# A change to a kernel

A Trainium2 kernel in raw Bass. Each change is traced through the code before it is run; then its result is given, and at the end why.

## The inputs

From the reference program:

~~~python
kernel_name = 'mk_xattn_seq_d4_seqx_r8_687a22'
~~~

The reference program's inputs, by name, type and shape:

~~~text
x: float32 [4, 256, 256]
ctx_2048: float32 [4, 64, 256]
mask_BxS2_ik0: int32 [4, 64]
mask_BxS2_bf1: bool [4, 64]
L0_xattn_q_w: float32 [256, 256]
L0_xattn_q_b: float32 [256]
L0_xattn_kv_w: float32 [256, 512]
L0_xattn_kv_b: float32 [512]
L0_xattn_out_w: float32 [256, 256]
L0_xattn_out_b: float32 [256]
L0_xattn_postnorm_w: float32 [256]
L0_xattn_mlp_w1: float32 [256, 1024]
L0_xattn_mlp_b1: float32 [1024]
L0_xattn_mlp_w2: float32 [1024, 256]
L0_xattn_mlp_b2: float32 [256]
L1_xattn_ln1_scale: float32 [256]
L1_xattn_ln1_offset: float32 [256]
L1_xattn_wq1: float32 [256, 2048]
L1_xattn_bq1: float32 [2048]
L1_xattn_wk1: float32 [256, 2048]
L1_xattn_bk1: float32 [2048]
L1_xattn_wv1: float32 [256, 2048]
L1_xattn_bv1: float32 [2048]
L1_xattn_wo1: float32 [2048, 256]
L1_xattn_bo1: float32 [256]
L1_xattn_bias_k1: float32 [1, 1, 16, 128]
L1_xattn_bias_v1: float32 [1, 1, 16, 128]
L1_xattn_ln2_scale: float32 [256]
L1_xattn_ln2_offset: float32 [256]
L1_xattn_wq2: float32 [256, 2048]
L1_xattn_bq2: float32 [2048]
L1_xattn_wk2: float32 [256, 2048]
L1_xattn_bk2: float32 [2048]
L1_xattn_wv2: float32 [256, 2048]
L1_xattn_bv2: float32 [2048]
L1_xattn_wo2: float32 [2048, 256]
L1_xattn_bo2: float32 [256]
L1_xattn_bias_k2: float32 [1, 1, 16, 128]
L1_xattn_bias_v2: float32 [1, 1, 16, 128]
L1_xattn_ln_mlp_scale: float32 [256]
L1_xattn_ln_mlp_offset: float32 [256]
L1_xattn_w_fc1: float32 [256, 1024]
L1_xattn_b_fc1: float32 [1024]
L1_xattn_w_fc2: float32 [1024, 256]
L1_xattn_b_fc2: float32 [256]
L2_xattn_ln1_w: float32 [256]
L2_xattn_ln1_b: float32 [256]
L2_xattn_q_w: float32 [256, 256]
L2_xattn_q_b: float32 [256]
L2_xattn_k_w: float32 [256, 256]
L2_xattn_k_b: float32 [256]
L2_xattn_v_w: float32 [256, 256]
L2_xattn_v_b: float32 [256]
L2_xattn_cproj_w: float32 [256, 256]
L2_xattn_cproj_b: float32 [256]
L2_xattn_ln2_w: float32 [256]
L2_xattn_ln2_b: float32 [256]
L2_xattn_fc_w: float32 [256, 1024]
L2_xattn_fc_b: float32 [1024]
L2_xattn_proj_w: float32 [1024, 256]
L2_xattn_proj_b: float32 [256]
L3_xattn_ln1_scale: float32 [256]
L3_xattn_ln1_offset: float32 [256]
L3_xattn_wq1: float32 [256, 2048]
L3_xattn_bq1: float32 [2048]
L3_xattn_wk1: float32 [256, 2048]
L3_xattn_bk1: float32 [2048]
L3_xattn_wv1: float32 [256, 2048]
L3_xattn_bv1: float32 [2048]
L3_xattn_wo1: float32 [2048, 256]
L3_xattn_bo1: float32 [256]
L3_xattn_bias_k1: float32 [1, 1, 16, 128]
L3_xattn_bias_v1: float32 [1, 1, 16, 128]
L3_xattn_ln2_scale: float32 [256]
L3_xattn_ln2_offset: float32 [256]
L3_xattn_wq2: float32 [256, 2048]
L3_xattn_bq2: float32 [2048]
L3_xattn_wk2: float32 [256, 2048]
L3_xattn_bk2: float32 [2048]
L3_xattn_wv2: float32 [256, 2048]
L3_xattn_bv2: float32 [2048]
L3_xattn_wo2: float32 [2048, 256]
L3_xattn_bo2: float32 [256]
L3_xattn_bias_k2: float32 [1, 1, 16, 128]
L3_xattn_bias_v2: float32 [1, 1, 16, 128]
L3_xattn_ln_mlp_scale: float32 [256]
L3_xattn_ln_mlp_offset: float32 [256]
L3_xattn_w_fc1: float32 [256, 1024]
L3_xattn_b_fc1: float32 [1024]
L3_xattn_w_fc2: float32 [1024, 256]
L3_xattn_b_fc2: float32 [256]
~~~

## The kernel

This version passes the check below. Parts that the changes do not touch are left out, as marked.

~~~python
import numpy as np
from contextlib import ExitStack
import concourse.bass as bass
from concourse import mybir
F32 = mybir.dt.float32
F32R = mybir.dt.float32r
I32 = mybir.dt.int32
U8 = mybir.dt.uint8
ACT = mybir.ActivationFunctionType
ALU = mybir.AluOpType
AX = mybir.AxisListType
P = 128
D = 256
DH = D // P
B = 4
S = 256
C = 64
# ... lines 18 to 23 left out
F = 1024
FT = F // P
# ... lines 26 to 32 left out
COLS = {}
# ... lines 34 to 59 left out
def rows_before(phase):
    n = 0
    for name, k in UPDATES:
        if name == phase:
            return n
        n += k
    return n
# ... lines 67 to 73 left out
def build(nc, t):
    ctx = ExitStack()
    with ctx:
        def sb(name, shape, dt=F32):
            return ctx.enter_context(nc.sbuf_tensor(name, shape, dt))
# ... lines 79 to 94 left out
        def overlay(name, shape, dt):
            with nc.sbuf_tensor(name, shape, dt) as tile:
                return tile
        arena_r = overlay("arena_r", [P, 16384], F32R)
# ... lines 99 to 110 left out
        first_r = overlay("first_r", [P, 2 * 4 * KEYS0], F32R)
        late_slots = overlay("late_slots", [P, 2 * 4 * KEYS0 + 3 * VT0 * P], F32)
# ... lines 113 to 127 left out
        bo = sb("bo", [1, 5, D])
        first_q = overlay("first_q", [P, 2 * 4 * 2 * S], F32R)
        Q0 = first_q[:, :].rearrange("p (m j e n) -> p m j e n", m=2, j=4, e=2)
        ring = sb("ring", [P, RING, WIDTH])
        wp2 = ring[:, 0:2, 0:4 * D]
# ... lines 133 to 142 stand in the diff
        hL = overlay("hL", [P, 2, DH, 2 * P], F32R)
        hT = sb("hT", [P, 2, DH, 2 * P])
        hH = sb("hH", [P, 2, DH, 2 * P], F32R)
        stat = sb("stat", [P, 2, 2, 6])
        mv = sb("mv", [P, 2, 2, 2])
# ... lines 148 to 154 left out
        def pT0(n):
# ... lines 156 to 160 left out
            at = 2 * 4 * KEYS0 + (k - 5) * VT0 * P
            return late_slots[:, at:at + VT0 * P]
# ... lines 163 to 170 left out
        hid = arena[:, 0:4096].rearrange("p (k f n) -> p k f n", k=2, f=FT)
        hidL = arena_r[:, 0:4096].rearrange("p (k f n) -> p k f n", k=2, f=FT)
        hidH = arena_r[:, 5632:9728].rearrange("p (k f n) -> p k f n", k=2, f=FT)
        ps = ctx.enter_context(nc.psum_tensor("ps", [P, 8, 512], F32))
# ... lines 175 to 247 left out
        rows_done = sem("rows_done")
# ... lines 249 to 257 left out
        hm_ready = sem("hm_ready")
        hH_step = sem("hH_step")
        hs_ready = sem("hs_ready")
        w_step = sem("w_step")
        w_split = sem("w_split")
        hidL_ready = sem("hidL_ready")
        f1_ps = sem("f1_ps")
        hid_ready = sem("hid_ready")
        f2_ps = sem("f2_ps")
        dve_step = sem("dve_step")
        def col(name, i=0, n=1):
            at = COLS[name][0] + i
            return cols[:, at:at + n]
# ... lines 271 to 273 left out
            if b == 0 and l > 0:
                bank, half = (((0, 4, 5, 6) if l == 2 else (0, 1, 2, 5))[f // 2], f % 2)
            else:
                bank, half = f // 2, f % 2
            return ps[:, bank, half * 256:(half + 1) * 256]
# ... lines 279 to 285 stand in the diff
            return n // 16, 4 * (n // 8 % 2) + n % 4, n // 4 % 2
        def base0_out(t):
            bank = 7 - t if t < 4 else 7
            return ps[:, bank, 0:S] if t % 2 else ps[:, bank, 0:KEYS0]
        def v0_out(b, j):
# ... lines 291 to 296 stand in the diff
        def _(sp):
            sp.dma_start(w0, t["w0"]).then_inc(in_base, 16)
            sp.dma_start(kinT[:, :, 0, :], t["kinT"][:, :, 0, :]).then_inc(in_base, 16)
            sp.dma_start(cols[:, :], t["cols"]).then_inc(in_vec, 16)
            sp.dma_start(mask_i[:, :], t["mask_i"]).then_inc(in_vec, 16)
# ... lines 302 to 304 left out
            def load_mlp(l):
                if l > 0:
                    sp.wait_ge(rows_done, rows_before(f"M{l - 1}") + B)
# ... lines 308 to 319 left out
            def spread0(b, m):
                q = 2 * b + m
                for w, (spare, at) in enumerate(((spare_k, slice(0, KEYS0)), (spare_q, slice(KEYS0, KEYS0 + S)))):
                    sp.wait_ge(hl_ready, 2 * q + w + 1)
                    sp.dma_start(spare[b, m].rearrange("c p n -> p c n"), HL[:, m, :, at].bitcast(F32))\
# ... lines 325 to 334 left out
                for block, part in enumerate((0, 1, 0)):
                    sp.dma_start(K0[32 * block:32 * block + 32, m, :, :].bitcast(F32),
                                 spare_k[b, m, part].rearrange("(j q) n -> q j n", j=4)).then_inc(in_k0[m], 16)
                sp.wait_ge(hl_out[1], 16 * (q + 1))
                for block, part in enumerate((0, 0, 1)):
                    for e in range(2):
                        at = 32 * block + 16 * e
                        sp.dma_start(Q0[at:at + 16, m, :, e, :].bitcast(F32),
# ... lines 343 to 369 left out
            sp.wait_ge(rows_done, rows_before("M1"))
            sp.dma_start(ctxD, t["ctxD"]).then_inc(in_l2, 16)
            load_mlp(2)
            sp.wait_ge(rows_done, rows_before("M2"))
# ... lines 374 to 376 left out
            for b in range(B):
                sp.wait_ge(rows_done, rows_before("M3") + b + 1)
# ... lines 379 to 381 left out
        def _(pool):
# ... lines 383 to 399 left out
            def add_row(dst, n, name):
                g.tensor_tensor(dst[:, n, :], x[:, n, :], brow[:, ROWS.index(name), :], ALU.add).then_inc(xb_ready, 1)
            pool.wait_ge(in_vec, 64)
            def keys(a, heads):
                scale, shift = lnb[:, a % 2, 0, 0:D], lnb[:, a % 2, 1, 0:D]
                for h in heads:
                    n = a * H + h
                    k = n % 2
                    if h == 0:
                        pool.wait_ge(in_ln, 16 * (a + 1))
                        g.tensor_tensor(shift, shift, scale, ALU.subtract).then_inc(g_ready, 1)
# ... lines 411 to 419 left out
                    else:
                        pool.wait_ge(vacc_ready, n)
                        g.tensor_tensor(vacc[:, :], vacc[:, :], vpart[:, k, :], ALU.add).then_inc(vacc_ready, 1)
            def split_weights(l, j):
                c, high = j // 2, j % 2 == 0
                part = slice(c % 2 * 512, c % 2 * 512 + 512)
                two = slice(2 * (c - 4), 2 * (c - 4) + 2)
                w = w1[:, c // 2, part] if c < 4 else w2[:, two, :]
                wH = w1H[:, c // 2, part] if c < 4 else w2H[:, two, :]
                wL = w1L[:, c // 2, part] if c < 4 else w2L[:, two, :]
# ... lines 430 to 435 left out
                else:
                    pool.wait_ge(w_step, 8 * l + c + 1)
                    g.tensor_tensor(wL, w, wH.bitcast(F32), ALU.subtract).then_inc(w_split, 1)
            def power(phase, i, width):
                n, k = norms_before(phase) + i, i % 2
                pool.wait_ge(var_ready, n + 1)
                g.tensor_tensor(rstd[:, k, 0:width], var[:, k, 0:width], neg_half[:, 0:width], ALU.pow)\
                    .then_inc(rstd_ready, 1)
            for n in range(TILES * PAIRS):
# ... lines 445 to 454 left out
                if n in (53, 55):
                    power("M0", (n - 53) // 2, 2)
            def first_norms(a):
                power(f"T{a}", 0, 1)
                power(f"T{a}", 1, 1)
            def tokens(a):
                for n in range(TILES):
                    k = n % 2
                    if n + 3 < TILES:
                        power(f"T{a}", n + 3, 1)
# ... lines 465 to 467 left out
                    g.tensor_tensor(x[:, n, :], x[:, n, :], crow[:, :], ALU.add).then_inc(xb_ready, 1)
                    pool.wait_ge(rinv_ready, 8 * a + n + 1)
                    pm = prob[:, k, 0:HALF].rearrange("p (h c) -> p h c", c=C)
                    g.tensor_tensor(pm, pm, rinv[:, k, 0:H // 2].unsqueeze(2).broadcast_to([P, H // 2, C]), ALU.mult)\
                        .then_inc(p_ready, 1)
                    if a % 2 == 1:
                        split_weights(a, 2 * n)
                        split_weights(a, 2 * n + 1)
# ... lines 476 to 491 stand in the diff
                        pool.wait_ge(rows_done, rows_before("M1"))
                        g.memset(arena[:, 9728:12800], 0.0).then_inc(kc_clear, 1)
            pool.wait_ge(xb_ready, TILES)
            mlp_rows(0, "L0_mlp_b2")
            first_norms(0)
            keys(0, range(2))
            power("T0", 2, 1)
# ... lines 499 to 502 left out
            power("T1", 2, 1)
# ... lines 504 to 506 left out
            power("L2", 0, 1)
            power("L2", 1, 1)
            for n in range(TILES):
                if n + 2 < TILES:
                    power("L2", n + 2, 1)
# ... lines 512 to 516 left out
            power("M2", 0, 2)
            power("M2", 1, 2)
# ... lines 519 to 521 left out
            power("T2", 2, 1)
# ... lines 523 to 526 left out
            power("T3", 2, 1)
# ... lines 528 to 530 left out
        @block.tensor
        def _(pe):
            mm = nc.tensor.matmul
            def project():
                for n, (kind, i) in enumerate(JOBS):
# ... lines 536 to 538 left out
                    if kind == "kc":
                        for d in range(DH):
                            mm(o[:, 0:B * C], wp2[:, d, 512 + i * P:512 + (i + 1) * P], ctxT[:, 0, d, :],
                               start=(d == 0), stop=False)
                        mm(o[:, 0:B * C], e16q[:, :], mask2[:, :], start=False, stop=True).then_inc(proj_ps, 1)
                    else:
                        for d in range(DH):
                            mm(o[:, 0:D], ctxD[:, d, i, :], vw2[:, 0, d, :], start=(d == 0), stop=False)
                        mm(o[:, 0:D], ones[0:1, :], bo[:, 4, :], start=False, stop=True).then_inc(proj_ps, 1)
            def turn_m(l, b):
                n, k = l * B + b, b % 2
                pe.wait_ge(zm_ready, n + 1)
                if b >= 1:
                    pe.wait_ge(hm_ready, n)
                for d in range(DH):
                    for u in range(2):
                        at = d * 256 + u * P
                        last = nc.tensor.transpose(ps[:, turn_bank(l, b), at:at + P],
                                                   z[:, k, u, d * P:(d + 1) * P], ident[:, :])
                last.then_inc(zmT_ps, 1)
            def up(l, b, fs):
                n, k = l * B + b, b % 2
                if fs[0] == 0:
                    pe.wait_ge(hs_ready, n + 1)
                    if b == 0:
# ... lines 564 to 570 stand in the diff
                        mm(o, w1H[:, d, block], hH[:, k, d, :], start=(d == 0), stop=False)
# ... lines 572 to 594 stand in the diff
                def base(t):
                    b, m, w = t // 4, t // 2 % 2, t % 2
                    if t == 1:
                        pe.wait_ge(w0_scaled, 1)
                    for d in range(DH):
                        last = mm(base0_out(t), w0[:, w, d, m * P:(m + 1) * P], kinT[:, d, b, C * w:KEYS0],
                                  start=(d == 0), stop=(d == 1))
                    last.then_inc(base_ps, 1)
                def values_of(b, j):
                    o = v0_out(b, j)
                    if j < 2:
                        for v in range(2):
                            for d in range(DH):
                                at = C * j + v * P
                                last = mm(o[:, v * P:(v + 1) * P], kinT[:, d, b, at:at + P], vw0[:, d, :, j, :],
                                          start=(d == 0), stop=(d == 1))
                    else:
                        for d in range(DH):
                            mm(o[0:C, 0:P], kinT[:, d, b, S:KEYS0], vw0[:, d, :, 0, :], start=(d == 0), stop=(d == 1))
                            last = mm(o[C:P, 0:P], kinT[:, d, b, 0:C], vw0[:, d, :, 1, :], start=(d == 0), stop=(d == 1))
                    last.then_inc(v0_ps, 1)
                def scores(n):
# ... lines 617 to 627 left out
                    for e in range(2):
                        last = mm(ps[:, 2 * (n % 2) + e, 0:KEYS0], Q0[0:97, m, j, e, u * P:(u + 1) * P],
# ... lines 630 to 641 left out
                def values(n):
# ... lines 643 to 647 left out
                    for c in range(VT0):
                        for i in range(n, n + 4):
                            b, r, u = step0(i)
                            at = slice(32 * (r % 4), 32 * (r % 4) + 32)
                            last = mm(ps[at, 6, u * P:(u + 1) * P], V0[:, b, c, r, :], pT0(i)[:, c * P:(c + 1) * P],
                                      start=(c == 0), stop=(c == VT0 - 1))
                    last.then_inc(pv0_ps, 1)
                def output(g):
# ... lines 656 to 659 left out
                    for d in range(DH):
                        last = mm(ps[:, bank, 256:512], oT0[:, g // 2 % 2, g % 2, d, :], ow0[:, d, :],
                                  start=(d == 0), stop=(d == 1))
                    last.then_inc(o_ps, 1)
                def aside(step, b):
# ... lines 665 to 677 left out
                    elif step == 6 and b >= 1:
                        pe.wait_ge(rows_done, 2 * (b - 1) + 1)
                        output(2 * (b - 1) + 1)
                    elif step == 8 and more:
                        if b >= 1:
                            pe.wait_ge(rows_done, 2 * b)
# ... lines 684 to 721 left out
                pe.wait_ge(hm_ready, 2)
                output(TILES - 1)
            def heads_kv(a, h):
                n = a * H + h
                k, w = n % 2, ring[:, n % RING, :]
                pe.wait_ge(in_ring[n % RING], 16 * (n // RING + 1))
                if h >= 2:
                    pe.wait_ge(k_rest, n - 1)
                    pe.wait_ge(v_ready, n - 1)
                for d in range(DH):
                    mm(ps[:, k, 0:B * C], w[:, d * P:(d + 1) * P], ctxT[:, 0, d, :], start=(d == 0), stop=(d == 1))
                for d in range(DH):
                    last = mm(ps[:, k, 256:512], w[:, 256 + d * P:256 + (d + 1) * P], ctxT[:, h % 2, d, :],
                              start=(d == 0), stop=(d == 1))
                last.then_inc(kv_ps, 1)
            def turn_z(tile, n):
                k, at = tile % 2, 256 if tile == 1 else 0
# ... lines 739 to 745 left out
            def keys(a, seq):
                l, i = ATTN[a]
                def products(h):
# ... lines 749 to 760 left out
                    if h == 0:
                        pe.wait_ge(rows_done, rows_before(f"T{a}"))
# ... lines 763 to 776 left out
            def tokens(a, seq):
                base = seq * TILES
                pe.wait_ge(a_act, H * (a + 1))
                def constant_row():
                    pe.wait_ge(vacc_ready, H * (a + 1))
                    mm(ps[:, 6, 0:D], ones[:, :], vacc[:, :], start=True, stop=False)
                    mm(ps[:, 6, 0:D], ones[0:1, :], bo[:, a, :], start=False, stop=True).then_inc(crow_ps, 1)
# ... lines 784 to 809 left out
                def output(g):
# ... lines 811 to 814 left out
                    else:
                        pe.wait_ge(rows_done, rows_before(f"T{a}") + g)
# ... lines 817 to 849 left out
            def attend2(seq):
                base = seq * TILES
                pe.wait_ge(rows_done, rows_before("L2"))
# ... lines 853 to 856 left out
                def queries(g):
# ... lines 858 to 860 left out
                    for m in range(4):
                        for d in range(DH):
                            last = mm(ps[:, 4, m * P:(m + 1) * P], wp2[:, d, m * P:(m + 1) * P], hT[:, g % 2, d, 0:P],
                                      start=(d == 0), stop=(d == 1))
                    last.then_inc(q_ps, 1)
                def scores(g):
# ... lines 867 to 870 left out
                    for m in range(4):
                        for s in range(2):
                            at = slice(C * s, C * s + C)
                            last = mm(ps[:, s, m * P:(m + 1) * P], qT2[at, k, m, :], KC[at, m, b, :], start=True, stop=True)
# ... lines 875 to 883 left out
                def values(g):
# ... lines 885 to 888 left out
                    for s in range(2):
                        for w in range(2):
                            for m in range(4):
                                c = 4 * s + m
                                at = slice(32 * m, 32 * m + 32)
                                what = VC[:, b, c, :, :].rearrange("p e c -> p (e c)") if w == 0 else sums_of[:, :]
                                last = mm(ps[at, 2, w * D + s * P:w * D + (s + 1) * P], what, pT[:, k, c, :],
                                          start=True, stop=True)
                    last.then_inc(pv_ps, 1)
                def output(g):
                    pe.wait_ge(oT_ready, g + 1)
                    if g >= 1:
                        pe.wait_ge(rows_done, rows_before("L2") + g)
                    for d in range(DH):
                        last = mm(ps[:, 3, 0:D], oT[:, g % 2, d, :], vw2[:, 1, d, :], start=(d == 0), stop=(d == 1))
# ... lines 904 to 915 left out
                for i in range(TILES + 2):
# ... lines 917 to 926 left out
                    if i == TILES - 1:
                        turn_m(2, 0)
                    elif i == TILES:
                        turn_m(2, 1)
                        pe.wait_ge(s_used, base + TILES)
                        up(2, 0, range(0, 4))
                    if 1 <= i <= TILES:
                        values(i - 1)
                    if i == TILES + 1:
# ... lines 936 to 956 stand in the diff
            keys(0, 0)
            tokens(0, 0)
            keys(1, 1)
            tokens(1, 1)
            mlp(1)
# ... lines 962 to 968 left out
        def job_out(eng, copy, n):
            kind, i = JOBS[n]
            o = ps[:, n % 7, :]
            if kind == "kc":
                c = COLS["L2_k_b"][0] + i
                for j in range(4):
                    at = slice(32 * j, 32 * j + 32)
                    last = copy(KC[at, i, :, j % 2 * C:(j % 2 + 1) * C], o[at, 0:B * C].rearrange("p (b n) -> p b n", b=B),
                                cols[at, c:c + 1])
# ... lines 978 to 981 left out
        @block.scalar
        def _(act):
            a_ = nc.scalar.activation
            def copy(out, in_, bias):
                if bias is None:
                    return a_(out, in_, ACT.Copy)
                return a_(out, in_, ACT.Identity, bias=bias)
            act.wait_ge(pool_set, 1)
            a_(mx2[:, 0, 0:1], ones[:, 0:1], ACT.Exp)
            act.wait_ge(in_vec, 64)
            def base0(t):
                m, w = t // 2 % 2, t % 2
                b, at = t // 4, slice(KEYS0, KEYS0 + S) if w else slice(0, KEYS0)
# ... lines 995 to 999 left out
                a_(HL[:, m, 0, at], base0_out(t), ACT.Identity,
                   bias=qb0[:, m:m + 1] if w else col("L0_k_b", m)).then_inc(base_copied, 1)
            def values_of0(b, j):
                act.wait_ge(v0_ps, 3 * b + max(j, 1) + 1)
                o = v0_out(b, j)
                if j < 2:
                    last = a_(V0[:, b, 3 * j:3 * j + 2, :, HD * j:HD * j + HD],
                              o.rearrange("p (t r c) -> p t r c", t=2, r=PAIRS), ACT.Copy)
                else:
                    a_(V0[0:C, b, 2, :, 0:HD], o[0:C, 0:P].rearrange("p (r c) -> p r c", r=PAIRS), ACT.Copy)
                    last = a_(V0[C:P, b, 2, :, HD:2 * HD], o[C:P, 0:P].rearrange("p (r c) -> p r c", r=PAIRS), ACT.Copy)
                last.then_inc(v0_ready, 1)
            def exp0(n):
# ... lines 1013 to 1017 left out
                for e in range(2):
                    last = a_(prob0[:, n % 4, e * KEYS0:(e + 1) * KEYS0], ps[:, 2 * (n % 2) + e, 0:KEYS0], ACT.Exp,
                              bias=nb[:, n % 2, e:e + 1], scale=-1.0, accum_out=sm[:, n % 2, e:e + 1])
                last.then_inc(p0_ready, 1)
            def values0(half):
# ... lines 1023 to 1026 left out
                a_(oT0[:, b % 2, :, d, :], ps[:, 6, 0:2 * P].rearrange("p (u n) -> p u n", u=2), ACT.Identity,
                   bias=col("L0_v_b", d)).then_inc(o0_ready, 1)
            MLP = (("L0_postnorm_w", "zero", "L0_mlp_b1", ACT.Gelu_apprx_tanh),
# ... lines 1030 to 1032 left out
            def turned_m(l, b):
                n, k = l * B + b, b % 2
                scale, offset, _, _ = MLP[l]
                act.wait_ge(zmT_ps, n + 1)
                for dst in (hT, hH):
                    for d in range(DH):
                        last = a_(dst[:, k, d, :], ps[:, turn_bank(l, b), d * 256:(d + 1) * 256], ACT.Identity,
# ... lines 1040 to 1054 stand in the diff
            act.wait_ge(consts_ready, 1)
            for j in range(3):
                values_of0(0, j)
            for i in range(N + 4):
                step, b = i % 16, i // 16
                if i < N:
                    exp0(i)
                if b + 1 < B:
                    if step in (0, 2, 8, 10):
                        base0(4 * (b + 1) + (0, 2, 8, 10).index(step))
                    elif step == 12:
                        values_of0(b + 1, 0)
                        values_of0(b + 1, 1)
                    elif step == 14:
                        values_of0(b + 1, 2)
                if i == N - 1:
                    turned_m(0, 0)
                elif i == N + 1:
                    gelus(0, 0, range(0, 4))
                    turned_m(0, 1)
                elif i == N + 2:
                    gelus(0, 0, range(4, FT))
                if i >= 11 and i % 8 == 3:
                    values0(i // 8 - 1)
            def plus_one(n):
                at = 256 if n % TILES == 1 else 0
                act.wait_ge(zT_ps, n + (2 if n % TILES == 0 else 1))
                a_(hT[:, n % 2, :, 0:P], ps[:, 7, at:at + D].rearrange("p (d n) -> p d n", d=DH), ACT.Identity,
                   bias=ones[:, 0:1]).then_inc(h_ready, 1)
            def scaled(n, scale, offset, bank=7):
                k = n % 2
                act.wait_ge(zT_ps, n + 1)
                for d in range(DH):
                    last = a_(hT[:, k, d, 0:P], ps[:, bank, d * P:(d + 1) * P], ACT.Identity,
# ... lines 1089 to 1098 stand in the diff
                    act.wait_ge(kvd_ready, 1)
                for step in range(H + 1):
                    n = a * H + step
                    k = n % 2
                    if step < H:
# ... lines 1104 to 1106 left out
                        a_(KT[:, k, 0, :], ps[:, k, 0:B * C], ACT.Identity, bias=kvd[:, 0, n:n + 1]).then_inc(k_ready, 1)
                        if n >= 2:
                            act.wait_ge(vw_ps, n - 1)
                        a_(VT[:, k, :], ps[:, k, 256:512], ACT.Identity, bias=kvd[:, 1, n:n + 1]).then_inc(v_ready, 1)
                        if n >= 2:
                            act.wait_ge(vacc_ready, n - 1)
                        a_(vpart[:, k, :], ring[:, n % RING, WO:WO + D], ACT.Copy, scale=col(f"{l}_bias_v{i}", step))\
                            .then_inc(vpart_ready, 1)
                    if step >= 1:
# ... lines 1116 to 1118 left out
                        slots = slice(0, 4, 3) if h % 2 == 0 else slice(1, 3)
                        a_(A[:, :, :, h // 2, slots, :].rearrange("p d g s k -> p (d g) s k"),
                           ps[:, 2 + k, :].rearrange("p (dg s k) -> p dg s k", dg=4, s=2), ACT.Copy).then_inc(a_act, 1)
                        act.wait_ge(vw_ps, n + 1)
                        a_(VW[C:P, 1 - h % 2:B:2, h // 2, :], ps[C:P, 4 + k, :].rearrange("p (g n) -> p g n", g=2),
# ... lines 1124 to 1127 left out
            def tokens(a, seq):
                base = seq * TILES
                scale = float(HK) ** -0.5
                def turned_p(g):
                    n, k = base + g, g % 2
                    act.wait_ge(pT_ps, n + 1)
                    for half in range(2):
                        last = a_(pT[:, k, 4 * half:4 * half + 4, :],
                                  ps[:, 3 + half, :].rearrange("p (c n) -> p c n", c=4), ACT.Copy)
                    last.then_inc(pT_act, 1)
                for g in range(TILES):
                    n, k = base + g, g % 2
                    act.wait_ge(sub_half, 8 * a + g + 1)
                    a_(prob[:, k, 0:HALF], prob[:, k, 0:HALF], ACT.Exp, scale=-scale).then_inc(e_half, 1)
                    act.wait_ge(s_used, n + 1)
                    a_(prob[:, k, HALF:H * C], prob[:, k, HALF:H * C], ACT.Exp, scale=-scale)
                    act.wait_ge(mx2_ready, 8 * a + g + 1)
                    a_(prob[:, k, H * C:PN], mx2[:, k, :], ACT.Exp, scale=-scale).then_inc(e_ready, 1)
# ... lines 1146 to 1149 left out
                    if a % 2 == 1 and g == TILES - 2:
                        turned_m(a, 0)
                if a % 2 == 1:
                    turned_m(a, 1)
                    gelus(a, 0, range(0, 4))
                turned_p(TILES - 1)
                if a % 2 == 1:
                    gelus(a, 0, range(4, FT))
            def attend2(seq):
# ... lines 1159 to 1165 left out
                for i in range(TILES + 1):
                    if i >= 1:
                        n, k = base + i - 1, (i - 1) % 2
                        act.wait_ge(pT_ps, n + 1)
                        for half in range(2):
                            last = a_(pT[:, k, 4 * half:4 * half + 4, :],
# ... lines 1172 to 1200 left out
        def _(dve):
            v = nc.vector
            steps = [0]
            def link(ins):
                steps[0] += 1
                ins.then_inc(dve_step, 1)
                dve.wait_ge(dve_step, steps[0])
# ... lines 1208 to 1215 left out
            v.tensor_scalar(qb0[:, :], col("L0_q_b", 0, DH), -1.0 / HD, None, ALU.mult).then_inc(w0_scaled, 1)
            at_k, at_bias = COLS["L1_bk1"][0], COLS["L1_bias_k1"][0]
            v.tensor_tensor(kvd[:, :, :].rearrange("p w n -> p (w n)"), cols[:, at_k:at_k + 8 * H],
                            cols[:, at_bias:at_bias + 8 * H], ALU.subtract).then_inc(kvd_ready, 1)
# ... lines 1220 to 1223 left out
            def split0(t):
                m, w = t // 2 % 2, t % 2
                at = slice(KEYS0, KEYS0 + S) if w else slice(0, KEYS0)
                dve.wait_ge(base_copied, t + 1)
                v.scalar_tensor_tensor(HL[:, m, 1, at], base0_out(t),
                                       qb0[:, m:m + 1] if w else col("L0_k_b", m), HL[:, m, 0, at].bitcast(F32),
                                       ALU.add, ALU.subtract).then_inc(hl_ready, 1)
# ... lines 1231 to 1249 left out
            def rows0(g):
# ... lines 1251 to 1253 left out
                v.tensor_tensor(x0[:, g, :], ps[:, bank, 256:512], x0[:, g, :], ALU.add).then_inc(rows_done, 1)
            def spread(src, k, u, rms):
                if rms:
                    link(v.tensor_tensor_reduce(sq[:, 0:D], src, src, 1.0 / D, 0.0, ALU.mult, ALU.add, mv[:, k, u, 1:2]))
                else:
                    link(v.bn_stats(stat[:, k, u, :], src))
                    link(v.bn_aggr(mv[:, k, u, :], stat[:, k, u, :]))
                return v.tensor_scalar(var[:, k, u:u + 1], mv[:, k, u, 1:2], 1e-6 if rms else 1e-5, None, ALU.add)
            def normalise(dst, src, k, u, rms):
                if rms:
                    return v.tensor_scalar(dst, src, rstd[:, k, u:u + 1], None, ALU.mult)
                return v.tensor_scalar(dst, src, mv[:, k, u, 0:1], rstd[:, k, u:u + 1], ALU.subtract, ALU.mult)
            def mlp_spread(l, b):
                src, rms = (x0, True) if l == 0 else (x, False)
                for u in range(2):
                    last = spread(src[:, 2 * b + u, :], b % 2, u, rms)
                last.then_inc(var_ready, 1)
            def mlp_z(l, b):
                src, rms = (x0, True) if l == 0 else (x, False)
                k = b % 2
                if b >= 2:
                    dve.wait_ge(zmT_ps, l * B + b - 1)
                elif l >= 1:
                    dve.wait_ge(zT_ps, (1, 2, 4)[l - 1] * TILES + TILES - 1 + b)
                dve.wait_ge(rstd_ready, norms_before(f"M{l}") + b + 1)
                for u in range(2):
                    last = normalise(z[:, k, u, :], src[:, 2 * b + u, :], k, u, rms)
                last.then_inc(zm_ready, 1)
            def mlp_split(l, b):
                dve.wait_ge(hm_ready, l * B + b + 1)
                v.tensor_tensor(hL[:, b % 2, :, :], hT[:, b % 2, :, :], hH[:, b % 2, :, :].bitcast(F32), ALU.subtract)\
                    .then_inc(hs_ready, 1)
            N = TILES * PAIRS
            for i in range(N + 3):
# ... lines 1288 to 1298 left out
                if i == 50:
                    dve.wait_ge(rows_done, 2)
                    mlp_spread(0, 0)
                elif i == 52:
                    dve.wait_ge(rows_done, 4)
                    mlp_spread(0, 1)
                elif i in (56, 58):
                    mlp_z(0, (i - 56) // 2)
                elif i == N:
                    mlp_split(0, 0)
            def weights(a, h):
# ... lines 1310 to 1315 left out
                link(v.tensor_tensor_reduce(sq[:, :], ring[:, n % RING, 2 * D:WO], lnb[:, a % 2, 1, :], 1.0 / D, 0.0,
                                            ALU.mult, ALU.add, rho[:, k:k + 1]))
# ... lines 1318 to 1320 left out
                link(v.tensor_scalar(wq[:, k, 0, :], u[:, k, :], rho[:, k:k + 1], None, ALU.add))
                v.scalar_tensor_tensor(wq[:, k, 1, :], u[:, k, :], rho[:, k:k + 1], wq[:, k, 0, :].bitcast(F32),
                                       ALU.add, ALU.subtract).then_inc(wq_ready, 1)
            def keys_rest(a, h):
                n = a * H + h
                dve.wait_ge(v_ready, n + 1)
                v.scalar_tensor_tensor(KT[:, n % 2, 1, :], ps[:, n % 2, 0:B * C], kvd[:, 0, n:n + 1],
                                       KT[:, n % 2, 0, :].bitcast(F32), ALU.add, ALU.subtract).then_inc(k_rest, 1)
            def mlp(l):
                base = l * B
# ... lines 1331 to 1349 stand in the diff
                    first_z2()
                if l % 2 == 0:
                    dve.wait_ge(zmT_ps, base + B)
                    first_tiles(l, 3 * l // 2, lambda: None)
                add(B - 1)
# ... lines 1355 to 1387 left out
            def tokens(a, seq):
                base = seq * TILES
                def softmax(g):
# ... lines 1391 to 1394 left out
                    part = [slice(0, H // 2), slice(H // 2, H)]
                    def of(stats, half):
                        return stats[:, k, part[half]].unsqueeze(2).broadcast_to([P, H // 2, C])
                    for half in range(2):
# ... lines 1399 to 1402 left out
                        link(v.tensor_reduce(mx[:, k, part[half]], main[half], AX.X, ALU.max))
                        v.scalar_tensor_tensor(pm[half], of(mx, half), 0.0, main[half], ALU.max, ALU.subtract)\
                            .then_inc(sub_half if half == 0 else s_used, 1)
                    v.tensor_scalar(mx2[:, k, :], mx[:, k, :], 0.0, None, ALU.max).then_inc(mx2_ready, 1)
                    if a % 2 == 1 and g == TILES - 1:
                        mlp_split(a, 0)
# ... lines 1409 to 1412 left out
                    v.tensor_reduce(sm[:, k, part[0]], pm[0], AX.X, ALU.add)
                    dve.wait_ge(e_ready, n + 1)
                    link(v.tensor_reduce(sm[:, k, part[1]], pm[1], AX.X, ALU.add))
                    link(v.tensor_tensor(sm[:, k, :], sm[:, k, :], prob[:, k, H * C:PN], ALU.add))
# ... lines 1417 to 1419 left out
                def add(g):
                    dve.wait_ge(o_ps, TILES + base + g + 1)
                    dve.wait_ge(xb_ready, TILES * XB_AT[f"T{a}"] + g + 1)
                    v.tensor_tensor(x[:, g, :], ps[:, 6, 0:D], x[:, g, :], ALU.add).then_inc(rows_done, 1)
                for g in range(TILES):
# ... lines 1425 to 1428 left out
                    if a % 2 == 1 and g == TILES - 3:
                        dve.wait_ge(rows_done, rows_before(f"T{a}") + 2)
                        mlp_spread(a, 0)
                    elif a % 2 == 1 and g == TILES - 2:
                        mlp_z(a, 0)
                        dve.wait_ge(rows_done, rows_before(f"T{a}") + 4)
# ... lines 1435 to 1446 left out
            def attend2(seq):
                base = seq * TILES
                dve.wait_ge(rows_done, rows_before("L2"))
# ... lines 1450 to 1465 left out
                for i in range(TILES + 2):
# ... lines 1467 to 1481 left out
                    if i >= 2:
# ... lines 1483 to 1485 left out
                        v.tensor_tensor(x[:, g, :], ps[:, 3, 0:D], x[:, g, :], ALU.add).then_inc(rows_done, 1)
# ... lines 1487 to 1490 left out
                    if i == TILES - 3:
                        dve.wait_ge(rows_done, rows_before("L2") + 2)
                        mlp_spread(2, 0)
                    elif i == TILES - 2:
                        mlp_z(2, 0)
                        dve.wait_ge(rows_done, rows_before("L2") + 4)
# ... lines 1497 to 1539 left out
    for name, (at, n) in COLS.items():
# ... lines 1541 to 1600 left out
~~~

## The check

Each version is built for the chip and then run in the instruction-level simulator with its race detector on. The run must end, and the outputs must be finite and agree with the reference within bounds. A version can fail by a data race, a semaphore race, a deadlock, NaN or inf, wrong values, a read of memory that it has not written, or a refusal by the build. The simulator fills memory that was never written with NaN and refuses most reads of bytes that still belong to an earlier tile. The race detector takes semaphore waits and drains, with what follows from them, as order. Queue order serves between TensorE's matmuls and transposes, except in the row-tile case below; on another engine it does not order a compute instruction's write after an earlier compute instruction's read, whatever the distance. It also counts as data races, when nothing orders them, two engines on one PSUM bank and 32-partition quadrant, reads included; two matmuls from different row tiles of one tiling mode into one bank and quadrant; and two Pool instructions in which different Q7 cores both read or both write the same 16 partitions, the cores being counted from each operand's start partition. A wait on an engine's compute instruction covers its earlier compute instructions. Most reads of SBUF or PSUM bytes last written under another tensor's name are refused, padding included.

## Change 1, to the kernel above

~~~diff
--- before.py
+++ after.py
@@ -133,10 +133,11 @@
         vw2 = ring[:, 2, 0:4 * D].rearrange("p (w d n) -> p w d n", w=2, d=DH)
         w1L = overlay("w1L", [P, DH, F], F32R)
         w1 = sb("w1", [P, DH, F])
-        w2L = overlay("w2L", [P, FT, D], F32R)
+        w2_parts = overlay("w2_parts", [P, 3, FT, D], F32R)
         w2 = sb("w2", [P, FT, D])
         w1H = sb("w1H", [P, DH, F], F32R)
-        w2H = sb("w2H", [P, FT, D], F32R)
+        w2H_room = sb("w2H_room", [P, FT, D], F32R)
+        w2L, w2H = w2_parts[:, 0, :, :], w2_parts[:, 2, :, :]
         split_a = HL[:, :, :, :].rearrange("p m c n -> p (m c n)")
         KT = split_a[:, 0:4 * B * C].rearrange("p (k c n) -> p k c n", k=2, c=2)
         z = sb("z", [P, 2, 2, D])
@@ -279,7 +280,7 @@
         TURN_M = ((7, 7), (7, 7), (4, 7), (7, 7))
         SCORES = ((0, 1), (2, 5))
         def turn_bank(l, b):
-            return TURN_M[l][b] if b < 2 else 4
+            return TURN_M[l][b] if b < 2 else b + 2
         JOBS = [("kc", m) for m in range(4)] + [("vc", b) for b in range(B)]
         NJ = len(JOBS)
         def step0(n):
@@ -291,6 +292,10 @@
             if j < 2:
                 return ps[:, 7 if b else 3, 256 * j:256 * j + 256]
             return ps[:, 7 if b else 2, 0:P]
+        def ups_before(l, b):
+            return 3 * l * FT + min(b, 2) * FT
+        def down_banks(b):
+            return slice(6, 8) if b % 2 == 0 else slice(4, 6)
         block = ctx.enter_context(nc.Block())
         SEQ = (0, 1, 3, 4)
         @block.sync
@@ -476,16 +481,21 @@
                     if a % 2 == 1 and n >= TILES - 3 and n < TILES - 1:
                         power(f"M{a}", n - (TILES - 3), 2)
             def mlp_rows(l, name):
+                power(f"M{l}", 2, 2)
+                power(f"M{l}", 3, 2)
                 for b in range(B):
-                    if b + 2 < B:
-                        power(f"M{l}", b + 2, 2)
                     for n in (2 * b, 2 * b + 1):
                         if l > 0:
                             pool.wait_ge(zm_ready, l * B + b + 1)
                         add_row(x, n, name)
-                    for pair in range(FT // 2):
+                    if b == B - 1:
+                        for f in range(FT):
+                            pool.wait_ge(hid_ready, ups_before(l, 2) + f + 1)
+                            g.tensor_tensor(hidL[:, :, f, :], hid[:, :, f, :], hidH[:, :, f, :].bitcast(F32),
+                                            ALU.subtract).then_inc(hidL_ready, 1)
+                    for pair in range(FT // 2 if b < 2 else 0):
                         two = slice(2 * pair, 2 * pair + 2)
-                        pool.wait_ge(hid_ready, (l * B + b) * FT + 2 * pair + 2)
+                        pool.wait_ge(hid_ready, ups_before(l, b) + 2 * pair + 2)
                         g.tensor_tensor(hidL[:, (b + 1) % 2, two, :], hid[:, (b + 1) % 2, two, :], hidH[:, b % 2, two, :].bitcast(F32),
                                         ALU.subtract).then_inc(hidL_ready, 1)
                     if l == 1 and b == 1:
@@ -564,7 +574,7 @@
                         pe.wait_ge(w_split, 8 * l + 4)
                 for f in fs:
                     if b >= 1 and f % 2 == 0:
-                        pe.wait_ge(hid_ready, (n - 1) * FT + f + 2)
+                        pe.wait_ge(hid_ready, ups_before(l, b - 1) + f + 2)
                     block = slice(f * P, (f + 1) * P)
                     o = up_slot(l, b, f)
                     for d in range(DH):
@@ -572,23 +582,51 @@
                         mm(o, w1H[:, d, block], hL[:, k, d, :], start=False, stop=False)
                         last = mm(o, w1L[:, d, block], hH[:, k, d, :], start=False, stop=(d == 1))
                     last.then_inc(f1_ps, 1)
-                    if f == FT // 2 - 1 and 1 <= b < B - 1:
-                        turn_m(l, b + 1)
+                    if f == FT // 2 - 1 and b == 1:
+                        turn_m(l, 2)
+            def up_two(l):
+                pe.wait_ge(hs_ready, l * B + 4)
+                for f in range(FT):
+                    if f >= 4:
+                        pe.wait_ge(hid_ready, ups_before(l, 2) + f - 3)
+                    block = slice(f * P, (f + 1) * P)
+                    o = ps[:, f % 4, :].rearrange("p (k n) -> p k n", k=2)
+                    for d in range(DH):
+                        mm(o, w1H[:, d, block], hH[:, :, d, :], start=(d == 0), stop=False)
+                        mm(o, w1H[:, d, block], hL[:, :, d, :], start=False, stop=False)
+                        last = mm(o, w1L[:, d, block], hH[:, :, d, :], start=False, stop=(d == 1))
+                    last.then_inc(f1_ps, 1)
             def down(l, b):
-                n, k = l * B + b, b % 2
+                k = b % 2
                 if b == 0:
                     pe.wait_ge(w_split, 8 * l + 8)
+                elif b == 1:
+                    pe.wait_ge(hm_ready, l * B + 4)
                 else:
-                    pe.wait_ge(rows_done, rows_before(f"M{l}") + b)
+                    pe.wait_ge(rows_done, rows_before(f"M{l}") + b - 1)
                 for u in range(2):
                     at = slice(u * P, (u + 1) * P)
+                    o = ps[:, down_banks(b), :][:, u, :]
+                    low = hidL[:, 1 - k if b < 2 else k, :, at]
                     for f in range(FT):
-                        if u == 0 and f % 2 == 0:
-                            pe.wait_ge(hidL_ready, (n * FT + f) // 2 + 1)
-                        o = ps[:, 5 + u, 0:D]
-                        mm(o, hidH[:, k, f, at], w2H[:, f, :], start=(f == 0), stop=False)
-                        mm(o, hidH[:, k, f, at], w2L[:, f, :], start=False, stop=False)
-                        last = mm(o, hidL[:, 1 - k, f, at], w2H[:, f, :], start=False, stop=(f == FT - 1))
+                        if u == 0 and b == 2:
+                            pe.wait_ge(hid_ready, ups_before(l, 2) + f + 1)
+                        elif u == 0 and b < 2 and f % 2 == 0:
+                            pe.wait_ge(hidL_ready, 16 * l + 4 * b + f // 2 + 1)
+                        if b < B - 1:
+                            mm(o.rearrange("p (c n) -> p c n", c=2), hidH[:, k, f, at], w2_parts[:, 0:3:2, f, :],
+                               start=(f == 0), stop=False)
+                            if b < 2:
+                                last = mm(o[:, D:2 * D], low[:, f, :], w2H[:, f, :], start=False, stop=(f == FT - 1))
+                        else:
+                            mm(o[:, 0:D], hidH[:, k, f, at], w2H[:, f, :], start=(f == 0), stop=False)
+                            mm(o[:, 0:D], hidH[:, k, f, at], w2L[:, f, :], start=False, stop=False)
+                            last = mm(o[:, 0:D], low[:, f, :], w2H[:, f, :], start=False, stop=(f == FT - 1))
+                    if b == 2:
+                        for f in range(FT):
+                            if u == 0:
+                                pe.wait_ge(hidL_ready, 16 * l + 8 + f + 1)
+                            last = mm(o[:, D:2 * D], low[:, f, :], w2H[:, f, :], start=False, stop=(f == FT - 1))
                 last.then_inc(f2_ps, 1)
             def attend0():
                 N = TILES * PAIRS
@@ -936,21 +974,20 @@
                         up(2, 0, range(4, FT))
                         output(TILES - 1)
             def mlp(l):
-                base = l * B
-                for i in range(1, B + 1):
-                    if i == 1 and l == 2:
-                        up(l, i, range(0, 6))
-                        pe.wait_ge(rows_done, rows_before(f"M{l}"))
-                        up(l, i, range(6, FT))
-                    elif i < B:
-                        up(l, i, range(FT))
-                    elif l % 2 == 0:
-                        pe.wait_ge(hid_ready, (base + B - 1) * FT + 4)
-                        heads_kv(l, 0)
-                        heads_kv(l, 1)
-                    if i == 1:
-                        pe.wait_ge(rows_done, rows_before(f"M{l}"))
-                    down(l, i - 1)
+                up(l, 1, range(0, 6))
+                if l == 2:
+                    pe.wait_ge(rows_done, rows_before(f"M{l}"))
+                up(l, 1, range(6, FT))
+                pe.wait_ge(rows_done, rows_before(f"M{l}"))
+                turn_m(l, 3)
+                down(l, 0)
+                down(l, 1)
+                up_two(l)
+                down(l, 2)
+                if l % 2 == 0:
+                    heads_kv(l, 0)
+                    heads_kv(l, 1)
+                down(l, 3)
             pe.wait_ge(in_base, 32)
             attend0()
             mlp(0)
@@ -1040,15 +1077,14 @@
                                   scale=col(scale, d), bias=col(offset, d))
                 last.then_inc(hm_ready, 1)
             def gelus(l, b, fs):
-                n = l * B + b
                 _, _, bias, gelu = MLP[l]
                 for f in fs:
                     if f % 2 == 0:
-                        act.wait_ge(f1_ps, n * FT + f + 2)
+                        act.wait_ge(f1_ps, ups_before(l, b) + f + 2)
                     a_(hidH[:, b % 2, f, :], up_slot(l, b, f), gelu, bias=col(bias, f))
                     a_(hid[:, (b + 1) % 2, f, :], up_slot(l, b, f), gelu, bias=col(bias, f)).then_inc(hid_ready, 1)
-                    if f == FT // 2 - 1 and 1 <= b < B - 1:
-                        turned_m(l, b + 1)
+                    if f == FT // 2 - 1 and b == 1:
+                        turned_m(l, 2)
             N = TILES * PAIRS
             for t in range(4):
                 base0(t)
@@ -1089,10 +1125,14 @@
                               scale=col(scale, d), bias=col(offset, d))
                 last.then_inc(h_ready, 1)
             def mlp(l):
-                for b in range(1, B):
-                    if b >= 2:
-                        act.wait_ge(f2_ps, l * B + b - 1)
-                    gelus(l, b, range(FT))
+                _, _, bias, gelu = MLP[l]
+                gelus(l, 1, range(FT))
+                turned_m(l, 3)
+                for f in range(FT):
+                    act.wait_ge(f1_ps, ups_before(l, 2) + f + 1)
+                    o = ps[:, f % 4, :].rearrange("p (k n) -> p k n", k=2)
+                    a_(hidH[:, :, f, :], o, gelu, bias=col(bias, f))
+                    a_(hid[:, :, f, :], o, gelu, bias=col(bias, f)).then_inc(hid_ready, 1)
             def keys(a, seq):
                 l, i = ATTN[a]
                 if a == 0:
@@ -1331,19 +1371,22 @@
                 def add(b):
                     dve.wait_ge(f2_ps, base + b + 1)
                     dve.wait_ge(xb_ready, TILES * XB_AT[f"M{l}"] + 2 * b + 2)
-                    v.tensor_tensor(x[:, 2 * b:2 * b + 2, :], ps[:, 5:7, 0:D], x[:, 2 * b:2 * b + 2, :], ALU.add)\
-                        .then_inc(rows_done, 1)
+                    rows = x[:, 2 * b:2 * b + 2, :]
+                    if b < B - 1:
+                        link(v.tensor_tensor(rows, ps[:, down_banks(b), 0:D], rows, ALU.add))
+                        v.tensor_tensor(rows, ps[:, down_banks(b), D:2 * D], rows, ALU.add).then_inc(rows_done, 1)
+                    else:
+                        v.tensor_tensor(rows, ps[:, down_banks(b), 0:D], rows, ALU.add).then_inc(rows_done, 1)
                 mlp_split(l, 1)
-                for b in range(B):
-                    if b == 0:
-                        dve.wait_ge(rows_done, rows_before(f"M{l}"))
-                    if b + 2 < B:
-                        mlp_spread(l, b + 2)
-                        mlp_z(l, b + 2)
-                    if b >= 1:
-                        if b + 1 < B:
-                            mlp_split(l, b + 1)
-                        add(b - 1)
+                dve.wait_ge(rows_done, rows_before(f"M{l}"))
+                mlp_spread(l, 2)
+                mlp_spread(l, 3)
+                mlp_z(l, 2)
+                mlp_z(l, 3)
+                mlp_split(l, 2)
+                mlp_split(l, 3)
+                for b in range(B - 1):
+                    add(b)
                 if l == 1:
                     dve.wait_ge(zmT_ps, base + B)
                     dve.wait_ge(rows_done, rows_before("M1") + B // 2 + 1)
~~~

### Trace

1. Hunks in order.
 - Tensors: `w2_parts` [P,3,FT,D] is an overlay; `w2L` and `w2H` become its parts 0 and 2; `w2H_room` is new.
 - `turn_bank`: tile pair 3 moves to bank 5.
 - `ups_before` and `down_banks` are new (banks 6,7 for even b; 4,5 for odd b).
 - Pool `mlp_rows`: both powers come first; `hidL` for pairs 2 and 3 is made jointly per f.
 - PE: `up` loses one turn; `up_two` is new; `down` issues 512-column products; `mlp` is reordered.
 - ACT: `gelus` counts change and the joint gelus write both slots.
 - DVE: `add` is in two steps; spreads, z and splits are hoisted.

2. Do the three parts lie where intended? `overlay` frees on return, so the following `w2`, `w1H` and `w2H_room` take its bytes. Each is 2048 × 4 = 8192 bytes (`w1H` is 2×1024×4 = 8192). Part 0 is `w2`, part 1 is `w1H`, part 2 is `w2H_room`. Total room does not grow. `w2_parts[:, 0:3:2, f, :]` has step 4096 elements and skips part 1, so `w1H` bytes are not read under the wrong name. `split_weights` writes `wL` through `w2L`, named `w2_parts`; `w2H` is also written through that name. The wait `w_split, 8 * l + 8` precedes `down(l, 0)`. Nothing printed reads `w2H_room`.

3. Product legality. Moving operand: 2×256 = 512 columns. Output: `o.rearrange("p (c n) -> p c n", c=2)`, 2 KiB, one bank. Columns 0:256 receive hidH·w2L and 256:512 receive hidH·w2H. `start` at f=0 clears the bank once. The low products go to `o[:, D:2*D]` with start False and accumulate on set bits. Each u has its own bank, so no second start hits an open group. For b < 3 columns 0:D get no stop True of their own; the PSUM page says stop has no observable effect on hardware. `add` sums both halves. For b=3 the three products go to 0:D, and `add` reads only 0:D. The values agree.

4. Counts. hid_ready and f1_ps per layer: 8 (b=0), 8 (b=1), 8 (joint) = 24, matching `3 * l * FT`. For l=1 they start at 24; b=1 starts at 32; joint starts at 40. hidL_ready per layer: 4+4+8 = 16, matching `16 * l`. down(1), f=6, waits 16l+4+3+1 = 16l+8. down(2), f=7, waits 16l+16. f2_ps and rows_done remain four each.

5. Up banks. up(l,1) uses banks 0..3 in halves. up_two f=0 overwrites bank 0; were gelus(l,1) finished? down(1) has waited `hm_ready, l*B+4`, and `turned_m(l, 3)` follows gelus(l,1) on ACT, so that wait covers it. f=4 reuses bank 0 and waits ups+1, the second gelu of f=0, covering the first. f=7 waits ups+4. The `hs_ready` wait at l*B+4 covers both hL slots, which hold pair 2 in slot 0 and pair 3 in slot 1.

6. Turn banks. turn_m(l,2) in bank 4 comes after f=3; the hid_ready wait at f=2 is +4, which frees bank 4 for l=2 (f 2,3 of pair 0). turn_m(l,3) in bank 5 comes after all of up(l,1), whose f=6 wait is +8, freeing bank 5 in both layouts. SCORES bank 5 in L1 and L3 is read before `rows_done` reaches `rows_before(f"M{l}")`, which PE waits for first.

7. hT, hL and hH share or neighbour slots. turned_m(l,3) rewrites slot 1; up(l,1) read it. turn_m(l,3) is issued behind all of up(l,1), and its zmT_ps increment covers those matmuls. Slot 0: turn_m(l,2) is behind up(l,0).

8. Down banks. down(0) writes 6 and 7. Bank 7 was read by turned_m(l,1); turn_m(l,3) waited hm_ready l*B+3. Bank 6 readers are covered by the rows_done wait (DVE) and by the same ACT wait. down(1) writes 4 and 5, read by turned_m 2 and 3; hm_ready l*B+4 closes both. down(2) waits rows_done +1 (add 0 left banks 6,7); down(3) waits +2 (add 1 left banks 4,5).

9. Arena. Joint gelu f=0 writes both slots of hid and hidH. Readers down(0) and down(1) precede up_two on PE; f1_ps covers them. Pool's earlier reads and hidL writes are covered through PE's hidL_ready waits. Pool then waits each f, reads hid and hidH and writes hidL in place. `low` uses slot k for b≥2, and hid uses k too, so the indices agree.

10. Deadlock? DVE does split 1, spreads 2 and 3, then z2 needing zmT l*B+1 and z3 needing zmT l*B+2 and rstd of 3. Pool runs power 2 and 3 ahead of any hidL wait. PE at turn_m(l,2) needs zm for 2 and hm l*B+2. ACT reaches turned_m(l,2) after gelus f=3. PE turn_m(l,3) then needs zm for 3 and hm l*B+3. DVE splits need hm l*B+4, which ACT gives after gelus(1), with no dependence on down. down(2) needs add(0), after the splits. No cycle appears. The l=2 rows wait follows f=5, and DVE's last attend2 add depends on `output(TILES - 1)`, issued before mlp(2).

11. DVE hazards with queue order not trusted. Spread rewrites mv slot 1 after mlp_z(l,1) read it; `link` on bn_stats waits in between. In `add` the second update follows a `link`. The in-place x write is behind xb_ready, which for l>0 is behind zm_ready. Each add has one PSUM input.

12. After the MLP. heads_kv writes banks 0 and 1: down(2) waited for hid_ready of all eight f. turn_z writes bank 7, read by add(2). first_tiles and `first_z2` come after add(2) on DVE; the turn must await their z, but its wait is left out. The next products use banks 4 and 5 while add(3) may read 4 and 5. `pe.wait_ge(rows_done, rows_before(f"T{a}"))` at h=0 is printed; whether the first bank 4 product stands behind it is left out. The bank 4 job of `project` also becomes sensitive; its call site is left out, and attend2 begins with the `rows_before("L2")` wait.

13. Weighing: no fault shows in the printed lines. The riskiest new access is add(3) on bank 4 against the next phase's first bank 4 write, which the rows_done wait at h=0 appears to close. Second is the new up_two writes over banks 0..3, closed by `pe.wait_ge(hm_ready, l * B + 4)`. The forecast is a pass; if it fails, a race on bank 4 is the most likely form.

Verdict before the run: it passes the check (chance of passing: 77 in 100).

### Result

The version passed the check. It also gave the right result on a Trainium2 chip.

## Why change 1 passed

A near version read memory that it had not written, or went out of bounds:

~~~text
RuntimeError: Attempt to read data for sbuf tensor w2_parts (id: 41) accessed memory that's potentially conflicting with
  - w2L (line 96, 
~~~

From that version to this one:

~~~diff
--- before.py
+++ after.py
@@ -134,9 +134,9 @@
         w1L = overlay("w1L", [P, DH, F], F32R)
         w1 = sb("w1", [P, DH, F])
-        w2L = overlay("w2L", [P, FT, D], F32R)
         w2_parts = overlay("w2_parts", [P, 3, FT, D], F32R)
         w2 = sb("w2", [P, FT, D])
         w1H = sb("w1H", [P, DH, F], F32R)
-        w2H = sb("w2H", [P, FT, D], F32R)
+        w2H_room = sb("w2H_room", [P, FT, D], F32R)
+        w2L, w2H = w2_parts[:, 0, :, :], w2_parts[:, 2, :, :]
         split_a = HL[:, :, :, :].rearrange("p m c n -> p (m c n)")
         KT = split_a[:, 0:4 * B * C].rearrange("p (k c n) -> p k c n", k=2, c=2)
@@ -281,5 +281,5 @@
         SCORES = ((0, 1), (2, 5))
         def turn_bank(l, b):
-            return TURN_M[l][b] if b < 2 else (4, 7)[b - 2]
+            return TURN_M[l][b] if b < 2 else b + 2
         JOBS = [("kc", m) for m in range(4)] + [("vc", b) for b in range(B)]
         NJ = len(JOBS)
@@ -296,5 +296,5 @@
             return 3 * l * FT + min(b, 2) * FT
         def down_banks(b):
-            return slice(5, 7) if b % 2 == 0 else slice(4, 8, 3)
+            return slice(6, 8) if b % 2 == 0 else slice(4, 6)
         block = ctx.enter_context(nc.Block())
         SEQ = (0, 1, 3, 4)
~~~

The easiest break is the fused product in `down`. It streams `w2_parts[:, 0:3:2, f, :]`, so the low and high parts of the weight are both read under the name `w2_parts`. The deciding rule comes from the check's text: most reads of bytes last written under another tensor's name are refused.

In this version `w2L, w2H = w2_parts[:, 0, :, :], w2_parts[:, 2, :, :]` makes both names slices of `w2_parts`. The Pool writes through `wL`, and the writes through `wH`, therefore carry the same name as the read.

Placement holds as well. `w2`, `w1H` and `w2H_room` are 8192 bytes per partition each, the size of one part. Part 0 lies over `w2` and part 2 over `w2H_room`. The step of two skips part 1, which lies over `w1H`.

The near version kept `w2L = overlay("w2L", [P, FT, D], F32R)` and a separate `w2H`. Its message refuses a read of `w2_parts` as conflicting with `w2L`, which is exactly the low part last written under the other name. The message is cut after `w2L`; that `w2H` would conflict too is likely, not shown.

PSUM reuse is kept by waits: `hm_ready, l * B + 4` before banks 4 and 5, and `rows_before(f"M{l}") + b - 1` before each later pair.

The trace in hindsight. The forecast was right. Step 2 decided it: it placed the three 8192-byte parts and noted that `wL` and `wH` are written under the name `w2_parts`. Steps 4, 5 and 8 recount correctly: 24 `hid_ready` increments and 16 `hidL_ready` increments a layer, and `rows_done` waits of plus 1 and plus 2 in `down(2)` and `down(3)`. Step 12 rested on left-out lines for the first writes to banks 4 and 7 after the MLP, and for the call site of `project`. The pass settles those doubts for the checker; the right result on the chip was one observed run.

To carry over. When one operand is made to span buffers that were separately named overlays, check that the last write of the spanned bytes before the new read goes through the same tensor name as that read, and that each part's offset matches the tensor that reserves its bytes.
